# A change to a kernel

A Trainium2 kernel in Tile. Each change is traced through the code before it is run; then its result is given, and at the end why.

## The inputs

From the reference program:

~~~python
kernel_name = 'mk_recurrent_d2_jaxref_r8_4ca49e'
~~~

The reference program's inputs, by name, type and shape:

~~~text
L0_attn_x: float32 [2, 1024, 256]
L0_attn_W_Q: float32 [256, 256]
L0_attn_W_K: float32 [128, 256]
L0_attn_W_V: float32 [128, 256]
L0_attn_W_O: float32 [256, 256]
L0_ffn_lut: float32 [16]
L0_ffn_gate_idx: int32 [688, 256]
L0_ffn_up_idx: int32 [688, 256]
L0_ffn_down_idx: int32 [256, 688]
L1_attn_Wx: float32 [256, 256]
L1_attn_Ww: float32 [256, 256]
L1_attn_bw: float32 [256]
L1_attn_Wk: float32 [256, 256]
L1_attn_Wv: float32 [256, 256]
L1_attn_Wr: float32 [256, 256]
L1_attn_Wout: float32 [256, 256]
L1_attn_gamma: float32 [256]
L1_attn_beta: float32 [256]
L1_ffn_gate_w: float32 [8, 256]
L1_ffn_expert_gate: float32 [8, 176, 256]
L1_ffn_expert_up: float32 [8, 176, 256]
L1_ffn_expert_down: float32 [8, 256, 176]
L1_ffn_shared_gate: float32 [352, 256]
L1_ffn_shared_up: float32 [352, 256]
L1_ffn_shared_down: float32 [256, 352]
~~~

## The kernel

This version passes the check below. Parts that the changes do not touch are left out, as marked.

~~~python
import math
from contextlib import ExitStack
import numpy as np
import concourse.bass as bass
import concourse.tile as tile
from concourse import mybir
from concourse.bass import ts
from concourse._compat import with_exitstack
F32 = mybir.dt.float32
I32 = mybir.dt.int32
AF = mybir.ActivationFunctionType
ALU = mybir.AluOpType
AX = mybir.AxisListType
P = 128
B = 2
S = 1024
NT = B * S
NTC = NT // P
CPB = S // P
E = 256
KC = E // P
NBLK = NT // 512
BC = 512 // P
EPS = 1e-5
HD = 16
KV = 8
SLOT = 32
NQT = 4
HS = 24
INTER = 688
LUT = 16
F0 = [(i * P, min(P, INTER - i * P)) for i in range((INTER + P - 1) // P)]
NF0 = len(F0)
WLUT = 2 * KC * INTER + NF0 * E
NLEV = 7
HALF = P // 2
NH = 64
NE = 8
EI = 176
EH = EI // 2
SH_CH = 2 * EI
FS = [(i * P, min(P, SH_CH - i * P)) for i in range((SH_CH + P - 1) // P)]
NFS = len(FS)
NTILE = (2 * NT + NE * (P - 1)) // P
C_ID = 0
C_BEF = P
C_COL = 2 * P
C_TOK = 3 * P
C_TIL = C_TOK + NTC
# ... lines 50 to 53 left out
):
    with ExitStack() as st:
        att = st.enter_context(tc.tile_pool(name="att", bufs=1))
        att2 = st.enter_context(tc.tile_pool(name="att2", bufs=2))
        psum = bass.MemoryType.PSUM
        one = st.enter_context(tc.tile_pool(name="one", bufs=3, space=psum))
        ctxp = st.enter_context(tc.tile_pool(name="ctxp", bufs=1, space=psum))
        def bank(name):
            return one.tile([P, 512], F32, tag="one", name=name)
# ... lines 63 to 86 left out
        def stats(b, lo):
            mv = att.tile([P, BC, 2], F32, name=f"mv_a{b}_{lo}")
            for k in range(BC):
                bst = att2.tile([P, 6], F32, tag="bst", name=f"bst_a{b}_{lo + k}", bufs=4)
                nc.vector.bn_stats(bst, xs[:, b * CPB + lo + k, :])
                nc.vector.bn_aggr(mv[:, k, :], bst)
            rstd = att.tile([P, BC], F32, name=f"rstd_a{b}_{lo}")
            nc.scalar.activation(rstd, mv[:, :, 1], AF.Sqrt, bias=epst)
            nc.vector.reciprocal(rstd, rstd)
            for k in range(BC):
                mvs[b, lo + k] = mv[:, k, 0:1]
                rstds[b, lo + k] = rstd[:, k : k + 1]
# ... lines 99 to 161 left out
        LSTEP = WLUT // 8
        codes = {}
        def decode(piece, j):
            at = slice(piece * LSTEP, (piece + 1) * LSTEP)
            if j == 0:
                codes[piece] = att2.tile([P, LSTEP], I32, tag="idx", name=f"idx_{piece}")
                nc.sync.dma_start(codes[piece], idx_d[:, at])
            dst = wlut[:, at]
            if j:
                dst = att2.tile([P, LSTEP], F32, tag="pick", name=f"pick_{piece}_{j}", bufs=1)
            nc.gpsimd.tensor_scalar(
                dst, codes[piece], float(j), lut[:, j : j + 1], ALU.is_equal, ALU.mult
            )
            if j:
# ... lines 176 to 182 stand in the diff
            for c in range(BC):
                nc.tensor.transpose(ps[:, ts(c, P)], qns[b][:, T, BC * h + c], ident)
            qT = att2.tile([P, 512], F32, tag=tag, name=f"{tag}_{g}_{h}")
            nc.scalar.copy(qT, ps)
            qTs[tag, g, h] = qT
        def largest(n, pair, apart=False):
            g, u = divmod(n, 16)
            b, T = divmod(g, NQT)
            c, half = divmod(u, 2)
            if (g, c) not in tops:
                tops[g, c] = att2.tile([P, 2, 4], F32, tag="top", name=f"top_{g}_{c}", bufs=4)
# ... lines 194 to 196 left out
                ps = big.tile([P, 2, 512], F32, tag="big", name=f"mx_{n}_{pair}")
                banks = [ps[:, k, :] for k in range(2)]
            qT = qTs["qTa", g, c // BC]
            for k in range(2):
                i = 2 * pair + k
                at = slice(SLOT * i, SLOT * (i + 1))
# ... lines 203 to 237 left out
        def gather(n):
# ... lines 239 to 244 left out
            if k == 0:
                cxs[g, h] = ctxp.tile([P, 512], F32, tag="cx", name=f"cx_{g}_{h}")
# ... lines 247 to 259 left out
        def divide(g, h):
            b, T = divmod(g, NQT)
            if b not in ctxs:
                ctxs[b] = att.tile([P, CPB, E], F32, tag="ctx", name=f"ctx_{b}")
            ps = bank(f"ctp_{g}_{h}")
            ct = cts.pop((g, h))
            for c in range(BC):
                nc.tensor.transpose(ps[:, ts(c, P)], ct[:, ts(c, P)], ident)
            psv = ps.rearrange("p (c i d) -> p c i d", c=BC, i=4)
            rd = att2.tile([P, BC, 4, 1], F32, tag="rd", name=f"rd_{g}_{h}")
            nc.vector.reciprocal(rd, psv[:, :, :, HD : HD + 1])
            nc.vector.tensor_tensor(
                ctxs[b][:, ts(h, BC), ts(T, 4 * HD)].rearrange("p c (i d) -> p c i d", i=4),
                psv[:, :, :, 0:HD],
# ... lines 274 to 286 stand in the diff
                    po[:, 0:E], cT[:, kc, :], wo[:, kc, :], start=(kc == 0), stop=(kc == KC - 1)
                )
            nc.scalar.copy(s_sb[:, t, :], po[:, 0:E])
        stats(0, 0)
        for c in range(BC):
            norm(0, c)
        turn_x(0, 0)
        stats(0, BC)
# ... lines 295 to 310 left out
        fill, proj = [], []
# ... lines 312 to 323 left out
        def top(pair, apart=False):
# ... lines 325 to 331 left out
            "g01 w20 w21 m1 g31 w23 w22 m0 g11 w02 w33 m0 g20 w31 w00 m1 m1 w01 w30 w11 m1 w10"
            " w03 m0 w12 m0 w13 w32"
        ).split()
        PERIODS = UNITS // 4
        beside = None
# ... lines 337 to 343 stand in the diff
                elif op[0] == "m":
                    top(int(op[1]))
                elif op[0] == "g":
                    gather(4 * (r - int(op[2])) + int(op[1]))
                if op == "m1" and q == 15:
                    for _ in range(4):
                        if decodes:
# ... lines 351 to 359 stand in the diff
            if half < 2 * GROUPS:
# ... lines 361 to 374 stand in the diff
                if f:
                    f.pop(0)()
@with_exitstack
def two_layer_kernel(
    ctx: ExitStack,
    tc: tile.TileContext,
    x_d,
    wqkv_d,
    wo_d,
# ... lines 384 to 389 stand in the diff
    gate_d,
    wgu_d,
    wd_d,
    wgs_d,
    wds_d,
    cst_d,
    msk_d,
    out_d,
):
    nc = tc.nc
    ctx.enter_context(tc.manual_schedule())
    pers = ctx.enter_context(tc.tile_pool(name="pers", bufs=1))
    small = ctx.enter_context(tc.tile_pool(name="small", bufs=2))
    hbm = ctx.enter_context(tc.tile_pool(name="hbm", bufs=1, space=bass.MemoryType.DRAM))
    def bank2(name):
        return big.tile([P, 2, 512], F32, tag="big", name=name)
    def bank1(name):
        return acc.tile([P, 512], F32, tag="acc", name=name)
    xs = pers.tile([P, NTC, E], F32, name="xs")
# ... lines 409 to 413 left out
    ident = cst[:, C_ID : C_ID + P]
    before = cst[:, C_BEF : C_BEF + P]
    cols = cst[:, C_COL : C_COL + P]
    tokid = cst[:, C_TOK : C_TOK + NTC]
    firsts = cst[:, C_TIL : C_TIL + NTILE + 1]
# ... lines 419 to 421 left out
    xnT = pers.tile([P, KC, NT], F32, name="xnT")
    s_sb = pers.tile([P, NTC, E], F32, name="s_sb")
# ... lines 424 to 428 left out
        ps = bank2(name)
        for kc in range(KC):
# ... lines 431 to 433 left out
    def merge(*streams):
        order = sorted(
            ((k + 0.5) / len(st), i, k) for i, st in enumerate(streams) for k in range(len(st))
        )
        for _, i, k in order:
            streams[i][k]()
    big = ctx.enter_context(tc.tile_pool(name="big", bufs=2, space=bass.MemoryType.PSUM))
    ffw = ctx.enter_context(ExitStack())
    wpool = ffw.enter_context(tc.tile_pool(name="ffw", bufs=1, side="right"))
# ... lines 443 to 445 left out
    wd0 = wlut[:, 2 * KC * INTER :].rearrange("p (k f) -> p k f", k=NF0)
    hT0 = {}
    def gate_up0(n, f, which):
        if f == 0 and which == 0:
            hT0[n] = pool0[0].tile([P, NF0, 512], F32, tag="hT", name=f"h0_{n}")
        lo, sz = F0[f]
        if which == 0:
            hT0["ps"] = bank2(f"gu0_{n}_{f}")
        ps = hT0["ps"]
        w = (wg0, wu0)[which]
        for kc in range(KC):
            nc.tensor.matmul(
                ps[:sz, which, :],
                w[:, kc, lo : lo + sz],
                xnT[:, kc, ts(n, 512)],
                start=(kc == 0),
                stop=(kc == KC - 1),
            )
        if which == 1:
# ... lines 465 to 474 stand in the diff
            lambda n=n, f=f, w=w: gate_up0(n, f, w)
# ... lines 476 to 525 stand in the diff
            st = small.tile([P, 6], F32, tag="bst", name=f"bst_{name}_{k}", bufs=4)
            nc.vector.bn_stats(st, src)
            nc.vector.bn_aggr(mv[:, k, :], st)
        sd = small.tile([P, BC], F32, tag="sd", name=f"sd_{name}")
        nc.scalar.activation(sd, mv[:, :, 1], AF.Sqrt, bias=epst)
# ... lines 531 to 538 stand in the diff
            xn = small.tile([P, E], F32, tag="xn", name=f"xn1_{t}", bufs=4)
            normalize(xn, xs[:, t, :], mv[:, k, 0:1], rstd[:, k : k + 1])
            nc.sync.dma_start(xn_h[ts(t, P), :], xn)
            rows.append(xn)
        xrows[n] = rows
        mv2, _, rstd2 = stats(rows, f"c{n}")
        mean = moe.tile([P, BC], F32, name=f"mean2_{n}")
        nc.vector.tensor_tensor(mean, mv2[:, :, 0], sd, ALU.mult)
        nc.vector.tensor_tensor(mean, mean, mv[:, :, 0], ALU.add)
        scale = moe.tile([P, BC], F32, name=f"scale2_{n}")
        nc.vector.tensor_tensor(scale, rstd, rstd2, ALU.mult)
        means2[n], scales2[n] = mean, scale
    def turn1(n):
        ps = transpose_block(xrows.pop(n), f"x1Tp_{n}")
        nc.scalar.copy(xnT[:, :, ts(n, 512)], ps)
    def logits(n):
        ps = bank1(f"logits_{n}")
        psv = ps[:, 0 : BC * NE].rearrange("p (t e) -> p t e", e=NE)
        for k in range(BC):
            for kc in range(KC):
                nc.tensor.matmul(
                    psv[:, k, :],
                    xnT[:, kc, ts(n * BC + k, P)],
                    gate[:, kc, :],
                    start=(kc == 0),
                    stop=(kc == KC - 1),
                )
        nc.vector.tensor_copy(pl[:, ts(n, BC), :], psv)
# ... lines 567 to 601 stand in the diff
            for kc in range(KC):
                nc.tensor.matmul(
                    ps[:sz, which, :],
                    wgs[:, kc, which * SH_CH + lo : which * SH_CH + lo + sz],
                    xnT[:, kc, ts(n, 512)],
                    start=(kc == 0),
                    stop=(kc == KC - 1),
# ... lines 609 to 772 stand in the diff
        xg = mt.tile([P, E], F32, tag="xg", name=f"xg_{i}", bufs=3)
        nc.gpsimd.indirect_dma_start(
            out=xg[:],
            out_offset=None,
            in_=xn_h[:, :],
            in_offset=bass.IndirectOffsetOnAxis(ap=who[:, i : i + 1], axis=0),
        )
        tiles["x", i] = xg
    def turn_x(i):
        ps = bank1(f"xgT_{i}")
        xg = tiles.pop(("x", i))
        for kc in range(KC):
# ... lines 785 to 788 left out
    def gate_up(i):
        e = nc.tensor.value_load(what[0:1, i : i + 1], min_val=0, max_val=NE - 1)
        tiles["e", i] = e
        ps = bank1(f"gue_{i}")
        xT = tiles.pop(("xT", i))
        for kc in range(KC):
# ... lines 795 to 801 left out
        sg = mt.tile([P, EI], F32, tag="sge", name=f"sge_{i}")
        nc.scalar.activation(sg, ps[:, 0:EI], AF.Silu)
        nc.vector.tensor_tensor(sg, sg, ps[:, EI : 2 * EI], ALU.mult)
        tiles["h", i] = sg
    def turn_h(i):
        ps = bank1(f"hgT_{i}")
        h = tiles.pop(("h", i))
# ... lines 809 to 815 stand in the diff
        e, hT = tiles.pop(("e", i)), tiles.pop(("hT", i))
        for k in range(2):
            nc.tensor.matmul(
                ps[:, 0:E],
                hT[:, k, :],
                wd[:, k, bass.ds(e * E, E)],
# ... lines 822 to 827 left out
    def experts():
        steps = []
# ... lines 830 to 836 left out
        return steps
    def collect(t):
        for k in range(2):
            yk = mt.tile([P, E], F32, tag=f"yk{k}", name=f"yk_{t}_{k}", bufs=YB)
            nc.gpsimd.indirect_dma_start(
                out=yk[:],
                out_offset=None,
                in_=y_h[:, :],
# ... lines 845 to 891 stand in the diff
        rows = []
        for k in range(BC):
            t = n * BC + k
            x2 = small.tile([P, E], F32, tag="xn", name=f"x2_{t}", bufs=4)
            normalize(x2, xs[:, t, :], means2[n][:, k : k + 1], scales2[n][:, k : k + 1])
            rows.append(x2)
        B_[n, "rows"] = rows
    def turn2(n):
# ... lines 900 to 916 stand in the diff
                nc.tensor.matmul(
                    pp[:, m, :],
                    wt[:, kc, ts(m, P)],
                    B_[n, "x"][:, kc, :],
                    start=(kc == 0),
                    stop=(kc == KC - 1),
                )
        bufs = 2 if what_ == "k" else 1
        dst = rec.tile([P, KC, 512], F32, tag=f"{what_}T", name=f"{what_}T_{n}", bufs=bufs)
        if what_ == "a":
            for m in range(KC):
                nc.scalar.activation(
                    dst[:, m, :], pp[:, m, :], AF.Sigmoid, bias=nbw[:, m : m + 1], scale=-1.0
                )
        elif what_ == "r":
            nc.scalar.activation(dst, pp, AF.Sigmoid)
        else:
            nc.scalar.copy(dst, pp)
        B_[n, what_] = dst
    def values(n, k):
        if k == 0:
            B_[n, "v"] = rec2.tile([P, BC, E], F32, tag="v", name=f"v_{n}")
        pp = bank1(f"vp_{n}_{k}")
        ppv = pp.rearrange("p (k d) -> p k d", k=2)
        for k2 in range(2):
            for kc in range(KC):
# ... lines 943 to 949 stand in the diff
        nc.scalar.copy(B_[n, "v"][:, k : k + 2, :], ppv)
    def inputs(n):
        return (
            [lambda: rows2(n), lambda: turn2(n)]
            + [lambda q=q: project(n, q) for q in "ark"]
            + [lambda k=k: values(n, k) for k in range(0, BC, 2)]
        )
    def diagonal(n, m):
        if m == 0:
            for par in range(2):
                at = half(par)
                nc.vector.tensor_tensor(rd[at, par], B_[n, "r"][at], B_[n, "a"][at], ALU.mult)
        ps = bank2(f"dia_{n}_{m}")
        psv = ps.rearrange("p a (c s) -> p a c s", c=BC)
        for c in range(BC):
            for par in range(2):
                at = half(par)
# ... lines 967 to 979 left out
    def level(n, lev):
# ... lines 981 to 989 left out
        ps = bank2(f"lev_{n}_{lev}")
        psv = ps.rearrange("p h (c a s) -> p (h c) a s", c=BC, a=2)
# ... lines 992 to 1005 left out
        for par in range(2):
            nc.vector.tensor_tensor(
                rv[:, par, :, 1, :],
                rv[:, par, :, 1, :],
                dec[:, :, 0:1].to_broadcast([P, q, m]),
                ALU.mult,
            )
        nc.vector.tensor_tensor(
# ... lines 1014 to 1019 stand in the diff
            .rearrange("p (n s) -> p n s", s=m)
            .unsqueeze(1)
            .to_broadcast([P, 16, nb, m]),
            ps.rearrange("p h (q n s) -> p (h q) n s", n=nb, s=m),
# ... lines 1024 to 1062 left out
    def reads(n):
        v = B_[n, "v"]
        py = bank2(f"y_{n}")
        pyv = py.rearrange("p m (c s) -> p m c s", c=BC)
        for c in range(BC):
# ... lines 1068 to 1077 left out
            for m in range(KC):
                for par in range(2):
                    at = half(par)
# ... lines 1081 to 1087 left out
        yT = rec.tile([P, KC, 512], F32, tag="yT", name=f"yT_{n}")
        nc.scalar.copy(yT, py)
        B_[n, "y"] = yT
    def result(n, k):
        po = bank1(f"s1_{n}_{k}")
        pov = po.rearrange("p (k d) -> p k d", k=2)
        for k2 in range(2):
            for m in range(KC):
# ... lines 1096 to 1102 stand in the diff
        nc.scalar.copy(s_sb[:, n * BC + k : n * BC + k + 2, :], pov)
    def recur(n):
        return (
            [lambda m=m: diagonal(n, m) for m in range(KC)]
            + [lambda lev=lev: level(n, lev) for lev in range(NLEV)]
# ... lines 1108 to 1144 stand in the diff
def _qkv_rows():
    q = np.empty((2, 2 * KV, 8), np.int64)
    k = np.empty((2, KV, 8), np.int64)
    for half in range(2):
        for dd in range(8):
            d = 8 * half + dd
            for hs in range(2 * KV):
                T, i = divmod(hs, 4)
# ... lines 1153 to 1158 left out
def _constants():
    f = np.float32
    pos = np.arange(S, dtype=f)
# ... lines 1162 to 1171 left out
    msk = np.zeros((P, NLEV, HALF), np.int32)
# ... lines 1173 to 1177 left out
def _arrays(i):
# ... lines 1179 to 1185 left out
    wo = _chunks(i["L0_attn_W_O"][:, rows].T, KC)
    down0 = np.zeros((NF0 * P, E), i["L0_ffn_down_idx"].dtype)
    down0[:INTER] = i["L0_ffn_down_idx"].T
    idx = np.concatenate(
        [
            _chunks(i["L0_ffn_gate_idx"].T, KC).reshape(P, -1),
            _chunks(i["L0_ffn_up_idx"].T, KC).reshape(P, -1),
            _chunks(down0, NF0).reshape(P, -1),
# ... lines 1194 to 1202 stand in the diff
    ds = np.zeros((NFS * P, E), np.float32)
    ds[:SH_CH] = i["L1_ffn_shared_down"].T
    down = i["L1_ffn_expert_down"].reshape(NE, E, 2, EH).transpose(3, 2, 0, 1)
    rope, cst, msk = _constants()
    arrays = {
        "x": i["L0_attn_x"].reshape(NT, E),
        "wqkv": _chunks(wqkv, KC),
        "wo": wo,
# ... lines 1211 to 1216 stand in the diff
        "gate": _chunks(i["L1_ffn_gate_w"].T, KC),
        "wgu": _chunks(gu.reshape(NE * 2 * EI, E).T, KC),
        "wd": down.reshape(EH, 2, NE * E),
        "wgs": _chunks(gs.T, KC),
        "wds": _chunks(ds, NFS),
        "cst": cst,
        "msk": msk,
    }
    return {f"in_{n}": np.ascontiguousarray(a) for n, a in arrays.items()}
def kernel(**inputs):
# ... lines 1227 to 1230 left out
    args = [
        nc.dram_tensor(n, a.shape, mybir.dt.from_np(a.dtype), kind="ExternalInput").ap()
# ... lines 1233 to 1239 left out
~~~

## The check

Each version is built for the chip and then run in the instruction-level simulator with its race detector on. The run must end, and the outputs must be finite and agree with the reference within bounds. A version can fail by a data race, a semaphore race, a deadlock, NaN or inf, wrong values, a read of memory that it has not written, or a refusal by the build. The simulator fills memory that was never written with NaN and refuses most reads of bytes that still belong to an earlier tile. Tile gives a tile its slot at its first write; tiles of one tag take their slots in the order in which the code first writes them, while other ready work may be reordered; a deadlock over slots is found when the kernel is built. The race detector takes semaphore waits and drains, with what follows from them, as order. Queue order serves between TensorE's matmuls and transposes, except in the row-tile case below; on another engine it does not order a compute instruction's write after an earlier compute instruction's read, whatever the distance. It also counts as data races, when nothing orders them, two engines on one PSUM bank and 32-partition quadrant, reads included; two matmuls from different row tiles of one tiling mode into one bank and quadrant; and two Pool instructions in which different Q7 cores both read or both write the same 16 partitions, the cores being counted from each operand's start partition. A wait on an engine's compute instruction covers its earlier compute instructions. Most reads of SBUF or PSUM bytes last written under another tensor's name are refused, padding included.

## Change 1, to the kernel above

~~~diff
--- before.py
+++ after.py
@@ -176,7 +176,12 @@
                 nc.gpsimd.tensor_tensor(wlut[:, at], wlut[:, at], dst, ALU.add)
         GROUPS = B * NQT
         UNITS = 16 * GROUPS
-        qTs, tops, es, cxs, cts, ctxs = {}, {}, {}, {}, {}, {}
+        qTs, tops, es, cxs, cts, ctxs, cTs = {}, {}, {}, {}, {}, {}, {}
+        def projections(b):
+            return [lambda: turn_c(b, 0)] + [
+                lambda c=c: (turn_c(b, c + 1) if c + 1 < CPB else None, project(b, c))
+                for c in range(CPB)
+            ]
         def turn_q(g, h, tag):
             b, T = divmod(g, NQT)
             ps = bank(f"{tag}p_{g}_{h}")
@@ -274,13 +279,17 @@
                 rd.to_broadcast([P, BC, 4, HD]),
                 ALU.mult,
             )
-        def project(b, c):
+        def turn_c(b, c):
             t = b * CPB + c
             ps = bank(f"cTp_{t}")
             for kc in range(KC):
                 nc.tensor.transpose(ps[:, ts(kc, P)], ctxs[b][:, c, ts(kc, P)], ident)
             cT = att2.tile([P, KC, P], F32, tag="cT", name=f"cT_{t}")
             nc.scalar.copy(cT, ps[:, 0:E].rearrange("p (k s) -> p k s", k=KC))
+            cTs[t] = cT
+        def project(b, c):
+            t = b * CPB + c
+            cT = cTs.pop(t)
             po = bank(f"so_{t}")
             for kc in range(KC):
                 nc.tensor.matmul(
@@ -337,7 +346,7 @@
         for r in range(PERIODS + 1):
             last = r == PERIODS
             if not ahead[1] and beside is None:
-                beside = tail()
+                beside = tail(bank)
             for q, op in enumerate(ORDER):
                 if op[0] == "w" and not last:
                     weigh(4 * r + int(op[1]), int(op[2]))
@@ -351,9 +360,8 @@
                             decode(*decodes.pop(0))
                     if fill:
                         fill.pop(0)()
-                    for f in proj[:2]:
-                        f()
-                    del proj[:2]
+                if proj and q in (3, 8, 14, 20):
+                    proj.pop(0)()
                 if beside and q in (2, 6, 11, 15, 20, 24):
                     beside.pop(0)()
             half = (r + 1) // 2 if r % 2 else (r + 4) // 2
@@ -361,14 +369,13 @@
                 turn_q(half // 2, half % 2, "qTb" if r % 2 else "qTa")
             if fill:
                 fill.pop(0)()
-            for f in proj[:2]:
-                f()
-            del proj[:2]
+            if proj:
+                proj.pop(0)()
             if r >= 2 and r % 2 == 0:
                 g, h = divmod(r // 2 - 1, 2)
                 divide(g, h)
                 if h == 1 and g % NQT == NQT - 1:
-                    proj += [lambda b=g // NQT, c=c: project(b, c) for c in range(CPB)]
+                    proj += projections(g // NQT)
         assert not (fill or decodes)
         while proj or beside:
             for f in (proj, beside):
@@ -384,6 +391,7 @@
     rope_d,
     lut_d,
     idx_d,
+    fold_d,
     w1_d,
     gb_d,
     bw_d,
@@ -465,10 +473,26 @@
             sg = pool0[0].tile([P, 512], F32, tag="sg", name=f"sg0_{n}_{f}")
             nc.scalar.activation(sg[:sz], ps[:sz, 0, :], AF.Silu)
             nc.vector.tensor_tensor(hT0[n][:sz, f, :], sg[:sz], ps[:sz, 1, :], ALU.mult)
+    def down0(n, k, bank):
+        t = n * BC + k
+        po = bank(f"d0_{t}")
+        for f, (lo, sz) in enumerate(F0):
+            nc.tensor.matmul(
+                po[:, 0:E],
+                hT0[n][:sz, f, ts(k, P)],
+                wd0[:sz, f, :],
+                start=(f == 0),
+                stop=(f == NF0 - 1),
+            )
+        g = pool0[0].tile([P, E], F32, tag="g", name=f"g0_{t}")
+        nc.scalar.activation(g, po[:, 0:E], AF.Silu)
+        sgt = pool0[0].tile([P, E], F32, tag="sgt", name=f"sgt0_{t}")
+        nc.gpsimd.tensor_tensor(sgt, s_sb[:, t, :], g, ALU.mult)
+        nc.gpsimd.tensor_tensor(xs[:, t, :], xs[:, t, :], sgt, ALU.add)
     EARLY = 2
     pool0 = []
     seq0 = ExitStack()
-    def tail():
+    def tail(bank):
         seq0.close()
         pool0.append(ffw.enter_context(tc.tile_pool(name="ff0", bufs=2, side="right")))
         return [
@@ -476,50 +500,34 @@
             for n in range(EARLY)
             for f in range(NF0)
             for w in range(2)
-        ]
+        ] + [lambda n=n, k=k: down0(n, k, bank) for n in range(EARLY) for k in range(BC)]
     b0 = seq0.enter_context(tc.tile_pool(name="b0", bufs=1, side="right"))
     attention(
         nc, tc, big, b0, small, xs, xnT, s_sb, wlut, ident, epst, wqkv_d, rope_d, lut_d, idx_d, wo_d, tail
     )
     acc = ctx.enter_context(tc.tile_pool(name="acc", bufs=4, space=bass.MemoryType.PSUM))
     moe = ctx.enter_context(tc.tile_pool(name="moe", bufs=1))
+    w1 = moe.tile([P, KC, 4, E], F32, name="w1")
+    nc.sync.dma_start(w1, w1_d)
+    gb = moe.tile([P, 2, KC], F32, name="gb")
+    nc.sync.dma_start(gb, gb_d)
+    bw = moe.tile([P, KC], F32, name="bw")
+    nc.sync.dma_start(bw, bw_d)
     gate = moe.tile([P, KC, NE], F32, name="gate")
     nc.sync.dma_start(gate, gate_d)
-    wgs = moe.tile([P, KC, 2 * SH_CH], F32, name="wgs")
-    nc.sync.dma_start(wgs, wgs_d)
+    msk = moe.tile([P, NLEV, HALF], I32, name="msk")
+    nc.sync.dma_start(msk, msk_d)
     wds = moe.tile([P, NFS, E], F32, name="wds")
     nc.sync.dma_start(wds, wds_d)
-    wgu = moe.tile([P, KC, NE * 2 * EI], F32, name="wgu")
-    nc.sync.dma_start(wgu, wgu_d)
-    wd = moe.tile([EH, 2, NE * E], F32, name="wd")
-    nc.sync.dma_start(wd, wd_d)
-    gb = moe.tile([P, 2, KC], F32, name="gb")
-    nc.sync.dma_start(gb, gb_d)
-    w1 = moe.tile([P, KC, 6, E], F32, name="w1")
-    nc.sync.dma_start(w1, w1_d)
-    bw = moe.tile([P, KC], F32, name="bw")
-    nc.sync.dma_start(bw, bw_d)
-    msk = moe.tile([P, NLEV, HALF], I32, name="msk")
-    nc.sync.dma_start(msk, msk_d)
     pl = moe.tile([P, NTC, NE], F32, name="lg")
-    ff0 = pool0[0]
+    rec = ctx.enter_context(tc.tile_pool(name="rec", bufs=1))
+    rec2 = ctx.enter_context(tc.tile_pool(name="rec2", bufs=2))
+    keep = ctx.enter_context(tc.tile_pool(name="keep", bufs=1))
+    rtp = ctx.enter_context(ExitStack())
+    shp = rtp.enter_context(tc.tile_pool(name="shp", bufs=1))
+    wgs = shp.tile([P, KC, 2 * SH_CH], F32, name="wgs")
+    nc.sync.dma_start(wgs, wgs_d)
     xrows, means2, scales2 = {}, {}, {}
-    def down0(n, k):
-        t = n * BC + k
-        po = bank1(f"d0_{t}")
-        for f, (lo, sz) in enumerate(F0):
-            nc.tensor.matmul(
-                po[:, 0:E],
-                hT0[n][:sz, f, ts(k, P)],
-                wd0[:sz, f, :],
-                start=(f == 0),
-                stop=(f == NF0 - 1),
-            )
-        g = ff0.tile([P, E], F32, tag="g", name=f"g0_{t}")
-        nc.scalar.activation(g, po[:, 0:E], AF.Silu)
-        sgt = ff0.tile([P, E], F32, tag="sgt", name=f"sgt0_{t}")
-        nc.gpsimd.tensor_tensor(sgt, s_sb[:, t, :], g, ALU.mult)
-        nc.gpsimd.tensor_tensor(xs[:, t, :], xs[:, t, :], sgt, ALU.add)
     def stats(rows, name):
         mv = small.tile([P, BC, 2], F32, tag="mv", name=f"mv_{name}")
         for k, src in enumerate(rows):
@@ -531,8 +539,11 @@
         rstd = small.tile([P, BC], F32, tag="rstd", name=f"rstd_{name}")
         nc.vector.reciprocal(rstd, sd)
         return mv, sd, rstd
+    first = {}
+    def measure1(n):
+        first[n] = stats([xs[:, n * BC + k, :] for k in range(BC)], f"b{n}")
     def norm1(n):
-        mv, sd, rstd = stats([xs[:, n * BC + k, :] for k in range(BC)], f"b{n}")
+        mv, sd, rstd = first.pop(n)
         rows = []
         for k in range(BC):
             t = n * BC + k
@@ -567,35 +578,13 @@
     def pair0(n, f):
         gate_up0(n, f, 0)
         gate_up0(n, f, 1)
-    for n in range(NBLK):
-        for k in range(BC):
-            down0(n, k)
-        if n + 1 < NBLK:
-            more = [lambda f=f: pair0(n + 2, f) for f in range(NF0)] if n + 2 < NBLK else []
-            norm1(n)
-            for f, step in enumerate(more):
-                step()
-                if f == 2:
-                    turn1(n)
-                if f == 3:
-                    logits(n)
-            if not more:
-                turn1(n)
-                logits(n)
-    norm1(NBLK - 1)
-    ffw.close()
-    rec = ctx.enter_context(tc.tile_pool(name="rec", bufs=1))
-    rec2 = ctx.enter_context(tc.tile_pool(name="rec2", bufs=2))
-    keep = ctx.enter_context(tc.tile_pool(name="keep", bufs=1))
-    shp = ctx.enter_context(tc.tile_pool(name="shp", bufs=1))
-    hS = {}
-    def total(t):
-        n, k = divmod(t, BC)
-        lo = n * 512 + k % 2 * E
-        return xnT[:, k // 2, lo : lo + E]
+    hS = keep.tile([P, 2, 512], F32, name="hS")
+    hS2 = keep.tile([FS[2][1], NBLK, 512], F32, name="hS2")
+    def middle(n, f):
+        if f == 2:
+            return hS2[:, n, :]
+        return xnT[:, f, ts(n - 1, 512)] if n else hS[:, f, :]
     def gate_up_s(n, f):
-        if f == 0:
-            hS[n] = shp.tile([P, NFS, 512], F32, tag="hS", name=f"hS_{n}")
         lo, sz = FS[f]
         ps = bank2(f"gus_{n}_{f}")
         for which in range(2):
@@ -609,164 +598,162 @@
                 )
         sg = shp.tile([P, 512], F32, tag="sgs", name=f"sgs_{n}_{f}")
         nc.scalar.activation(sg[:sz], ps[:sz, 0, :], AF.Silu)
-        nc.vector.tensor_tensor(hS[n][:sz, f, :], sg[:sz], ps[:sz, 1, :], ALU.mult)
-    def down_s(n, k):
-        po = bank1(f"ds_{n}_{k}")
-        for k2 in range(2):
-            for f, (lo, sz) in enumerate(FS):
-                nc.tensor.matmul(
-                    po[:, ts(k2, E)],
-                    hS[n][:sz, f, ts(k + k2, P)],
-                    wds[:sz, f, :],
-                    start=(f == 0),
-                    stop=(f == NFS - 1),
-                )
-        nc.scalar.copy(xnT[:, k // 2, ts(n, 512)], po)
-    def shared(n):
-        return [lambda f=f: gate_up_s(n, f) for f in range(NFS)] + [
-            lambda k=k: down_s(n, k) for k in range(0, BC, 2)
-        ]
-    rtp = ctx.enter_context(ExitStack())
-    rt_pool = rtp.enter_context(tc.tile_pool(name="route", bufs=1))
-    rt_two = rtp.enter_context(tc.tile_pool(name="route2", bufs=2))
+        nc.vector.tensor_tensor(middle(n, f)[:sz], sg[:sz], ps[:sz, 1, :], ALU.mult)
     RS = [P, NTC, NE]
-    def wide(ap):
-        return ap.unsqueeze(2).to_broadcast(RS)
-    def rt(name, shape=RS):
-        return rt_pool.tile(shape, F32, name=name)
     wts = keep.tile([P, 2, NTC], F32, name="wts")
     places = keep.tile([P, NTC, 2], I32, name="places")
     who = keep.tile([P, NTILE], I32, name="who")
     what = keep.tile([P, NTILE], I32, name="what")
     prow = prio.unsqueeze(1).to_broadcast(RS)
-    mx, sm, pr = rt("mx", [P, NTC]), rt("sm", [P, NTC]), rt("pr")
-    eq, left = rt("eq"), rt("left")
-    tops = [rt(f"top{k}", [P, NTC]) for k in range(2)]
-    hots = [rt(f"hot{k}") for k in range(2)]
-    both, all1 = rt("both"), rt("all1", [P, P])
-    pad0, pad1 = rt("pad0", [P, 8 + NTC, NE]), rt("pad1", [P, 8 + NTC, NE])
-    begun = rt("begun", [P, NE, NTC])
-    ends = [rt(f"ends{k}", [P, 4 + NE]) for k in range(2)]
-    nt, base = rt("nt", [P, NE]), rt("base")
-    pos, slot = rt("pos", [P, NTC, 2]), rt("slot", [P, NTC, 2])
-    past, owner = rt("past", [P, 2 * NTC, NTILE + 1]), rt("owner", [P, NTILE, NE])
-    inside, from_ = rt("inside", [P, 2 * NTC, NTILE]), rt("from", [P, NTILE])
-    def route_probs():
-        nc.gpsimd.memset(all1, 1.0)
-        nc.gpsimd.memset(pad0, 0.0)
-        nc.gpsimd.memset(pad1, 0.0)
-        for k in range(2):
-            nc.gpsimd.memset(ends[k], 0.0)
-        nc.vector.tensor_reduce(mx, pl, AX.X, ALU.max)
-        nc.vector.tensor_tensor(pl, pl, wide(mx), ALU.subtract)
-        nc.scalar.activation(pl, pl, AF.Exp)
-        nc.vector.tensor_reduce(sm, pl, AX.X, ALU.add)
-        nc.vector.reciprocal(sm, sm)
-        nc.vector.tensor_tensor(pr, pl, wide(sm), ALU.mult)
-    def route_top(k):
-        src = left if k else pr
-        first = rt(f"first{k}", [P, NTC])
-        nc.vector.tensor_reduce(tops[k], src, AX.X, ALU.max)
-        nc.vector.tensor_tensor(eq, src, wide(tops[k]), ALU.is_equal)
-        nc.vector.tensor_tensor(eq, eq, prow, ALU.mult)
-        nc.vector.tensor_reduce(first, eq, AX.X, ALU.max)
-        nc.vector.tensor_tensor(hots[k], eq, wide(first), ALU.is_equal)
-        if k == 0:
-            nc.vector.scalar_tensor_tensor(left, hots[k], -2.0, pr, ALU.mult, ALU.add)
-        else:
-            nc.vector.tensor_tensor(both, hots[0], hots[1], ALU.add)
-    def route_weights():
-        den = rt("den", [P, NTC])
-        nc.vector.tensor_tensor(den, tops[0], tops[1], ALU.add)
-        nc.vector.tensor_scalar(den, den, 1e-20, None, ALU.add)
-        nc.vector.reciprocal(den, den)
-        for k in range(2):
-            nc.vector.tensor_tensor(wts[:, k, :], tops[k], den, ALU.mult)
-    def route_rank():
-        flat = both.rearrange("p c e -> p (c e)")
-        ps = bank1("rank")
-        nc.tensor.matmul(ps[:, 0:P], before, flat, start=True, stop=True)
-        nc.tensor.matmul(ps[:, P : 2 * P], all1, flat, start=True, stop=True)
-        psv = ps[:, 0 : 2 * P].rearrange("p (a c e) -> p a c e", a=2, e=NE)
-        nc.vector.tensor_copy(pad0[:, 8:, :], psv[:, 1])
-        src, dst = pad0, pad1
+    def wide(ap):
+        return ap.unsqueeze(2).to_broadcast(RS)
+    def route():
+        rt_pool = rtp.enter_context(tc.tile_pool(name="route", bufs=1))
+        rt_two = rtp.enter_context(tc.tile_pool(name="route2", bufs=2))
+        ops = []
+        def rt(name, shape=RS):
+            return rt_pool.tile(shape, F32, name=name)
+        def do(f, *args):
+            ops.append(lambda: f(*args))
+        v = nc.vector
+        mx, sm, pr = rt("mx", [P, NTC]), rt("sm", [P, NTC]), rt("pr")
+        eq, left = rt("eq"), rt("left")
+        tops = [rt(f"top{k}", [P, NTC]) for k in range(2)]
+        firsts_ = [rt(f"first{k}", [P, NTC]) for k in range(2)]
+        hots = [rt(f"hot{k}") for k in range(2)]
+        both, all1 = rt("both"), rt("all1", [P, P])
+        pads = [rt(f"pad{k}", [P, 8 + NTC, NE]) for k in range(2)]
+        begun = eq.rearrange("p c e -> p (c e)").rearrange("p (e c) -> p e c", e=NE)
+        ends = [rt(f"ends{k}", [P, 4 + NE]) for k in range(2)]
+        nt, base, den = rt("nt", [P, NE]), left, rt("den", [P, NTC])
+        pos, slot = rt("pos", [P, NTC, 2]), rt("slot", [P, NTC, 2])
+        past = rt("past", [P, 2 * NTC, NTILE + 1])
+        owner = past.rearrange("p c t -> p (c t)")[:, 0 : NTILE * NE].rearrange(
+            "p (t e) -> p t e", e=NE
+        )
+        inside, from_ = rt("inside", [P, 2 * NTC, NTILE]), rt("from", [P, NTILE])
+        for a, value in [(all1, 1.0)] + [(a, 0.0) for a in pads + ends]:
+            nc.gpsimd.memset(a, value)
+        do(v.tensor_reduce, mx, pl, AX.X, ALU.max)
+        do(v.tensor_tensor, pl, pl, wide(mx), ALU.subtract)
+        do(nc.scalar.activation, pl, pl, AF.Exp)
+        do(v.tensor_reduce, sm, pl, AX.X, ALU.add)
+        do(v.reciprocal, sm, sm)
+        do(v.tensor_tensor, pr, pl, wide(sm), ALU.mult)
+        for k, src in enumerate((pr, left)):
+            do(v.tensor_reduce, tops[k], src, AX.X, ALU.max)
+            do(v.tensor_tensor, eq, src, wide(tops[k]), ALU.is_equal)
+            do(v.tensor_tensor, eq, eq, prow, ALU.mult)
+            do(v.tensor_reduce, firsts_[k], eq, AX.X, ALU.max)
+            do(v.tensor_tensor, hots[k], eq, wide(firsts_[k]), ALU.is_equal)
+            if k == 0:
+                do(v.scalar_tensor_tensor, left, hots[k], -2.0, pr, ALU.mult, ALU.add)
+        do(v.tensor_tensor, both, hots[0], hots[1], ALU.add)
+        psv = {}
+        def rank():
+            flat = both.rearrange("p c e -> p (c e)")
+            ps = bank1("rank")
+            nc.tensor.matmul(ps[:, 0:P], before, flat, start=True, stop=True)
+            nc.tensor.matmul(ps[:, P : 2 * P], all1, flat, start=True, stop=True)
+            psv[0] = ps[:, 0 : 2 * P].rearrange("p (a c e) -> p a c e", a=2, e=NE)
+        do(rank)
+        do(lambda: v.tensor_copy(pads[0][:, 8:, :], psv[0][:, 1]))
+        src, dst = pads
         for step in (1, 2, 4, 8):
-            nc.vector.tensor_tensor(
-                dst[:, 8:, :], src[:, 8:, :], src[:, 8 - step : 8 + NTC - step, :], ALU.add
+            do(
+                v.tensor_tensor,
+                dst[:, 8:, :],
+                src[:, 8:, :],
+                src[:, 8 - step : 8 + NTC - step, :],
+                ALU.add,
             )
             src, dst = dst, src
-        nc.vector.tensor_tensor(
+        do(
+            v.tensor_tensor,
             begun,
             src[:, 8 + NTC - 1, :].unsqueeze(2).to_broadcast([P, NE, NTC]),
             firsts[:, 0:NTC].unsqueeze(1).to_broadcast([P, NE, NTC]),
             ALU.is_gt,
         )
-        nc.vector.tensor_reduce(nt, begun, AX.X, ALU.add)
-        nc.vector.tensor_scalar(ends[0][:, 4:], nt, float(P), None, ALU.mult)
+        do(v.tensor_reduce, nt, begun, AX.X, ALU.add)
+        do(v.tensor_scalar, ends[0][:, 4:], nt, float(P), None, ALU.mult)
         e0, e1 = ends
         for step in (1, 2, 4):
-            nc.vector.tensor_tensor(
-                e1[:, 4:], e0[:, 4:], e0[:, 4 - step : 4 + NE - step], ALU.add
-            )
+            do(v.tensor_tensor, e1[:, 4:], e0[:, 4:], e0[:, 4 - step : 4 + NE - step], ALU.add)
             e0, e1 = e1, e0
-        nc.vector.tensor_tensor(base, src[:, 7 : 7 + NTC, :], psv[:, 0], ALU.add)
-        nc.vector.tensor_tensor(
-            base, base, e0[:, 3 : 3 + NE].unsqueeze(1).to_broadcast(RS), ALU.add
+        do(lambda: v.tensor_tensor(base, src[:, 7 : 7 + NTC, :], psv[0][:, 0], ALU.add))
+        do(
+            v.tensor_tensor,
+            base,
+            base,
+            e0[:, 3 : 3 + NE].unsqueeze(1).to_broadcast(RS),
+            ALU.add,
         )
         for k in range(2):
-            nc.vector.tensor_tensor(eq, hots[k], base, ALU.mult)
-            nc.vector.tensor_reduce(pos[:, :, k], eq, AX.X, ALU.add)
-        nc.vector.tensor_copy(places, pos)
-        nc.vector.tensor_tensor(
+            do(v.tensor_tensor, eq, hots[k], base, ALU.mult)
+            do(v.tensor_reduce, pos[:, :, k], eq, AX.X, ALU.add)
+        flat = pos.rearrange("p c k -> p (c k)")
+        shape = [P, 2 * NTC, NTILE + 1]
+        do(
+            v.tensor_tensor,
+            past,
+            flat.unsqueeze(2).to_broadcast(shape),
+            firsts.unsqueeze(1).to_broadcast(shape),
+            ALU.is_ge,
+        )
+        do(v.tensor_reduce, slot.rearrange("p c k -> p (c k)"), past, AX.X, ALU.add)
+        do(v.tensor_scalar, slot, slot, -1.0, -float(P), ALU.add, ALU.mult)
+        do(v.tensor_tensor, slot, slot, pos, ALU.add)
+        do(v.tensor_tensor, inside, past[:, :, 0:NTILE], past[:, :, 1 : NTILE + 1], ALU.subtract)
+        do(
+            v.tensor_tensor,
+            inside.rearrange("p (c k) t -> p c (k t)", k=2),
+            inside.rearrange("p (c k) t -> p c (k t)", k=2),
+            tokid.unsqueeze(2).to_broadcast([P, NTC, 2 * NTILE]),
+            ALU.mult,
+        )
+        at, whop = {}, []
+        def match(c):
+            at[c] = rt_two.tile([P, 2, P], F32, tag="at", name=f"at_{c}")
+            v.tensor_tensor(
+                at[c],
+                slot[:, c, :].unsqueeze(2).to_broadcast([P, 2, P]),
+                cols.unsqueeze(1).to_broadcast([P, 2, P]),
+                ALU.is_equal,
+            )
+        def ids(c):
+            if c == 0:
+                whop.append(bank1("who"))
+            for k in range(2):
+                nc.tensor.matmul(
+                    whop[0][:, 0:NTILE],
+                    at[c][:, k, :],
+                    inside[:, 2 * c + k, :],
+                    start=(c == 0 and k == 0),
+                    stop=(c == NTC - 1 and k == 1),
+                )
+        for c in range(NTC + 1):
+            if c < NTC:
+                do(match, c)
+            if c:
+                do(ids, c - 1)
+        do(lambda: v.tensor_copy(who, whop[0][:, 0:NTILE]))
+        do(
+            v.tensor_tensor,
             owner,
             firsts[:, 0:NTILE].unsqueeze(2).to_broadcast([P, NTILE, NE]),
             e0[:, 4:].unsqueeze(1).to_broadcast([P, NTILE, NE]),
             ALU.is_ge,
         )
-        nc.vector.tensor_reduce(from_, owner, AX.X, ALU.add)
-        nc.vector.tensor_scalar(what, from_, float(NE - 1), None, ALU.min)
-    def route_tiles():
-        flat = pos.rearrange("p c k -> p (c k)")
-        shape = [P, 2 * NTC, NTILE + 1]
-        nc.vector.tensor_tensor(
-            past,
-            flat.unsqueeze(2).to_broadcast(shape),
-            firsts.unsqueeze(1).to_broadcast(shape),
-            ALU.is_ge,
-        )
-        nc.vector.tensor_reduce(slot.rearrange("p c k -> p (c k)"), past, AX.X, ALU.add)
-        nc.vector.tensor_scalar(slot, slot, -1.0, -float(P), ALU.add, ALU.mult)
-        nc.vector.tensor_tensor(slot, slot, pos, ALU.add)
-        nc.vector.tensor_tensor(
-            inside, past[:, :, 0:NTILE], past[:, :, 1 : NTILE + 1], ALU.subtract
-        )
-        nc.vector.tensor_tensor(
-            inside.rearrange("p (c k) t -> p c (k t)", k=2),
-            inside.rearrange("p (c k) t -> p c (k t)", k=2),
-            tokid.unsqueeze(2).to_broadcast([P, NTC, 2 * NTILE]),
-            ALU.mult,
-        )
-    whop = []
-    def route_ids(c):
-        if c == 0:
-            whop.append(bank1("who"))
-        at = rt_two.tile([P, 2, P], F32, tag="at", name=f"at_{c}", bufs=3)
-        nc.vector.tensor_tensor(
-            at,
-            slot[:, c, :].unsqueeze(2).to_broadcast([P, 2, P]),
-            cols.unsqueeze(1).to_broadcast([P, 2, P]),
-            ALU.is_equal,
-        )
+        do(v.tensor_reduce, from_, owner, AX.X, ALU.add)
+        do(v.tensor_scalar, what, from_, float(NE - 1), None, ALU.min)
+        do(v.tensor_copy, places, pos)
+        do(v.tensor_tensor, den, tops[0], tops[1], ALU.add)
+        do(v.tensor_scalar, den, den, 1e-20, None, ALU.add)
+        do(v.reciprocal, den, den)
         for k in range(2):
-            nc.tensor.matmul(
-                whop[0][:, 0:NTILE],
-                at[:, k, :],
-                inside[:, 2 * c + k, :],
-                start=(c == 0 and k == 0),
-                stop=(c == NTC - 1 and k == 1),
-            )
-        if c == NTC - 1:
-            nc.vector.tensor_copy(who, whop[0][:, 0:NTILE])
+            do(v.tensor_tensor, wts[:, k, :], tops[k], den, ALU.mult)
+        return ops
     tiles = {}
     YB = 4
     def fetch(i):
@@ -809,7 +796,7 @@
         for k in range(2):
             nc.tensor.transpose(ps[:EH, ts(k, P)], h[:, ts(k, EH)], ident)
         hT = mt.tile([EH, 2, P], F32, tag="hTe", name=f"hTe_{i}")
-        nc.vector.tensor_copy(hT, ps[:EH, 0 : 2 * P].rearrange("p (k s) -> p k s", k=2))
+        nc.scalar.copy(hT, ps[:EH, 0 : 2 * P].rearrange("p (k s) -> p k s", k=2))
         tiles["hT", i] = hT
     def down(i):
         ps = bank1(f"dne_{i}")
@@ -845,47 +832,65 @@
                 in_offset=bass.IndirectOffsetOnAxis(ap=places[:, t, k : k + 1], axis=0),
             )
             tiles["y", t, k] = yk
+    def weights(t):
+        dg = mt.tile([P, 2, P], F32, tag="dg", name=f"dg_{t}")
+        for k in range(2):
+            nc.scalar.activation(dg[:, k, :], ident, AF.Copy, scale=wts[:, k, t : t + 1])
+        tiles["dg", t] = dg
     def combine(t):
-        g = total(t)
+        n, c = divmod(t, BC)
+        po = bank1(f"sum_{t}")
+        for f, (lo, sz) in enumerate(FS):
+            nc.tensor.matmul(
+                po[:, 0:E],
+                middle(n, f)[:sz, ts(c, P)],
+                wds[:sz, f, :],
+                start=(f == 0),
+                stop=False,
+            )
+        dg = tiles.pop(("dg", t))
         for k in range(2):
-            nc.vector.scalar_tensor_tensor(
-                g, tiles.pop(("y", t, k)), wts[:, k, t : t + 1], g, ALU.mult, ALU.add
-            )
-        nc.scalar.activation(g, g, AF.Silu)
+            nc.tensor.matmul(
+                po[:, 0:E], dg[:, k, :], tiles.pop(("y", t, k)), start=False, stop=(k == 1)
+            )
+        g = mt.tile([P, E], F32, tag="g", name=f"g1_{t}")
+        nc.scalar.activation(g, po[:, 0:E], AF.Silu)
         o = mt.tile([P, E], F32, tag="o", name=f"o_{t}")
         nc.vector.tensor_tensor(o, s_sb[:, t, :], g, ALU.mult)
         nc.vector.tensor_tensor(o, o, xs[:, t, :], ALU.add)
         nc.sync.dma_start(out_d[ts(t, P), :], o)
-    def combines(lo, hi):
-        steps = [lambda: collect(0), lambda: collect(1)] if lo == 0 else []
-        for t in range(lo, hi):
+    def combines():
+        steps = [lambda t=t: (collect(t), weights(t)) for t in range(2)]
+        for t in range(NTC):
             if t + 2 < NTC:
-                steps.append(lambda t=t: collect(t + 2))
+                steps.append(lambda t=t: (collect(t + 2), weights(t + 2)))
             steps.append(lambda t=t: combine(t))
         return steps
     nbw = rec.tile([P, KC], F32, name="nbw")
     wxw = rec.tile([P, KC, E], F32, name="wxw")
     zero = rec.tile([P, KC, NH], F32, name="zero")
     rd = rec.tile([P, 2, KC, 512], F32, name="rd")
+    fold = rd.rearrange("p a r s -> p (a r s)").rearrange("p (k f d) -> p k f d", k=KC, d=E)
+    nc.sync.dma_start(fold[:, :, 0:2, :], fold_d)
     w = rec.tile([P, BC, KC, 2, P], F32, name="w")
     B_ = {}
     last = {}
     def rec_setup():
         nc.vector.tensor_scalar(nbw, bw, -1.0, None, ALU.mult)
         nc.vector.memset(zero, 0.0)
-        nc.gpsimd.memset(rd, 0.0)
         ps = bank1("wxwp")
         psv = ps.rearrange("p (k d) -> p k d", k=KC)
         for kc in range(KC):
             for k in range(KC):
                 nc.tensor.matmul(
                     psv[:, kc, :],
-                    w1[:, k, 0, ts(kc, P)],
-                    w1[:, k, 4, :],
+                    fold[:, k, 0, ts(kc, P)],
+                    fold[:, k, 1, :],
                     start=(k == 0),
                     stop=(k == KC - 1),
                 )
         nc.scalar.copy(wxw, psv)
+        nc.gpsimd.memset(rd, 0.0)
     def half(par):
         return slice(64 * par, 64 * (par + 1))
     def rows2(n):
@@ -900,17 +905,16 @@
         ps = transpose_block(B_.pop((n, "rows")), f"x2Tp_{n}")
         x2T = rec.tile([P, KC, 512], F32, tag="x2T", name=f"x2T_{n}")
         for kc in range(KC):
-            nc.vector.tensor_scalar(
+            nc.scalar.activation(
                 x2T[:, kc, :],
                 ps[:, kc, :],
-                gb[:, 0, kc : kc + 1],
-                gb[:, 1, kc : kc + 1],
-                ALU.mult,
-                ALU.add,
+                AF.Identity,
+                bias=gb[:, 1, kc : kc + 1],
+                scale=gb[:, 0, kc : kc + 1],
             )
         B_[n, "x"] = x2T
     def project(n, what_):
-        wt = {"a": wxw, "r": w1[:, :, 1, :], "k": w1[:, :, 2, :]}[what_]
+        wt = {"a": wxw, "r": w1[:, :, 0, :], "k": w1[:, :, 1, :]}[what_]
         pp = bank2(f"{what_}p_{n}")
         for m in range(KC):
             for kc in range(KC):
@@ -943,7 +947,7 @@
                 nc.tensor.matmul(
                     ppv[:, k2, :],
                     B_[n, "x"][:, kc, ts(k + k2, P)],
-                    w1[:, kc, 3, :],
+                    w1[:, kc, 2, :],
                     start=(kc == 0),
                     stop=(kc == KC - 1),
                 )
@@ -1014,6 +1018,16 @@
             kv[:, :, 0, :], kv[:, :, 0, :], dec[:, :, 1:2].to_broadcast([P, q, m]), ALU.mult
         )
         nb = HALF // m
+        if nb <= 2:
+            for j in range(nb):
+                at = slice(2 * m * j, 2 * m * j + m)
+                nc.scalar.copy(
+                    w[at].rearrange("p c r a s -> p (c r a) s")[
+                        :, :, 2 * m * j + m : 2 * m * (j + 1)
+                    ],
+                    ps[at].rearrange("p h (q n s) -> p (h q) n s", n=nb, s=m)[:, :, j, :],
+                )
+            return
         nc.vector.copy_predicated(
             w.rearrange("p c r a (n h s) -> p (c r a) n h s", h=2, s=m)[:, :, :, 1, :],
             msk[:, lev, :]
@@ -1096,7 +1110,7 @@
                 nc.tensor.matmul(
                     pov[:, k2, :],
                     B_[n, "y"][:, m, ts(k + k2, P)],
-                    w1[:, m, 5, :],
+                    w1[:, m, 3, :],
                     start=(m == 0),
                     stop=(m == KC - 1),
                 )
@@ -1108,37 +1122,55 @@
             + [lambda: turn_k(n), lambda: states(n), lambda: reads(n)]
             + [lambda k=k: result(n, k) for k in range(0, BC, 2)]
         )
-    steps = shared(0) + shared(1)
-    steps.pop(0)()
-    steps.pop(0)()
+    def pair0(n, f):
+        gate_up0(n, f, 0)
+        gate_up0(n, f, 1)
+    def second(n):
+        return [lambda k=k: down0(n, k, bank1) for k in range(BC)]
+    def firsts1(n):
+        return [
+            lambda: measure1(n),
+            lambda: norm1(n),
+            lambda: turn1(n),
+            lambda: logits(n),
+        ]
+    main = [lambda f=f: pair0(2, f) for f in range(NF0)] + second(2)
+    main += [lambda f=f: pair0(3, f) for f in range(NF0)] + second(3)
+    early = firsts1(0)
+    early[2:2] = [rec_setup]
+    early += inputs(0)[:2] + firsts1(1) + inputs(0)[2:]
+    blk, third = recur(0), firsts1(2)
+    early += blk[:4]
+    for k in range(4):
+        early += [third[k], blk[4 + k]]
+    early += blk[8:9]
+    rest = blk[9:]
+    merge(main, early)
+    measure1(NBLK - 1)
+    rest.pop(0)()
+    norm1(NBLK - 1)
+    ffw.close()
+    late = ctx.enter_context(tc.tile_pool(name="late", bufs=1, side="right"))
+    wgu = late.tile([P, KC, NE * 2 * EI], F32, name="wgu")
+    nc.sync.dma_start(wgu, wgu_d)
+    wd = late.tile([EH, 2, NE * E], F32, name="wd")
+    nc.sync.dma_start(wd, wd_d)
+    gus = [lambda n=n, f=f: gate_up_s(n, f) for n in range(NBLK) for f in range(NFS)]
+    rest.pop(0)()
+    gus.pop(0)()
     turn1(NBLK - 1)
-    steps.pop(0)()
+    rest.pop(0)()
+    gus.pop(0)()
     logits(NBLK - 1)
-    rec_setup()
-    ids = [lambda c=c: route_ids(c) for c in range(NTC)]
-    merge(
-        [
-            route_probs,
-            lambda: route_top(0),
-            lambda: route_top(1),
-            route_weights,
-            route_rank,
-            route_tiles,
-        ],
-        steps,
-    )
-    merge(ids, inputs(0))
+    merge(route(), gus[:3] + rest + gus[3:] + inputs(1))
     rtp.close()
     mt = ctx.enter_context(tc.tile_pool(name="mt", bufs=2))
     ex = experts()
-    third = (len(ex) + 2) // 3
-    for n in range(NBLK):
-        beside = ex[n * third : (n + 1) * third]
-        if n + 1 < NBLK:
-            merge(recur(n), beside, inputs(n + 1))
-        else:
-            merge(recur(n), shared(2) + shared(3), combines(0, 2 * BC))
-    for step in combines(2 * BC, NTC):
+    cuts = [0, len(ex) * 3 // 10, len(ex) * 6 // 10, len(ex)]
+    for n in range(1, NBLK):
+        beside = ex[cuts[n - 1] : cuts[n]]
+        merge(recur(n), beside, inputs(n + 1) if n + 1 < NBLK else [])
+    for step in combines():
         step()
 def _chunks(w, n):
     return np.ascontiguousarray(w.reshape((n, P) + w.shape[1:]).swapaxes(0, 1))
@@ -1194,9 +1226,8 @@
         ],
         axis=1,
     )
-    w1 = np.stack(
-        [i["L1_attn_Wx"].T] + [i[f"L1_attn_{n}"] for n in ("Wr", "Wk", "Wv", "Ww", "Wout")], axis=1
-    )
+    fold = np.stack([i["L1_attn_Wx"].T, i["L1_attn_Ww"]], axis=1)
+    w1 = np.stack([i[f"L1_attn_{n}"] for n in ("Wr", "Wk", "Wv", "Wout")], axis=1)
     gb = np.stack([i["L1_attn_gamma"].reshape(KC, P).T, i["L1_attn_beta"].reshape(KC, P).T], 1)
     gu = np.stack([i["L1_ffn_expert_gate"], i["L1_ffn_expert_up"]], axis=1)
     gs = np.concatenate([i["L1_ffn_shared_gate"], i["L1_ffn_shared_up"]], axis=0)
@@ -1211,6 +1242,7 @@
         "rope": rope,
         "lut": np.broadcast_to(i["L0_ffn_lut"][None, :], (P, LUT)),
         "idx": idx,
+        "fold": _chunks(fold, KC),
         "w1": _chunks(w1, KC),
         "gb": gb,
         "bw": i["L1_attn_bw"].reshape(KC, P).T,
~~~

### Trace

1. Hunks in order.
- Attention: `project` is split into `turn_c` and `project` through `cTs`, tag `cT`, pool `att2`.
- `beside = tail(bank)`. `proj` is popped at four q slots and at period end.
- `down0` moves up and takes `bank`. `tail` gains 8 `down0` steps.
- Pools `rec`, `rec2`, `keep`, `shp` open before `ffw` closes. `w1` shrinks to 4 matrices. `wgu` and `wd` move to `late`, right side.
- `measure1` is split from `norm1`. `hS`/`hS2`/`middle` replace `down_s`.
- `route()` becomes a list of ops, with `begun`, `base` and `owner` as views.
- hT copy moves to ScalarE. `weights` adds tag `dg`. `combine` accumulates in PSUM.
- `fold` is a view of `rd`. x2T goes to ScalarE. `level` gets a branch for `nb <= 2`.
- Main schedule and host arrays change.

2. `projections`: step 0 is turn_c(0), then (turn_c(1), project(0)), and so on to (None, project(7)). `cT` has 2 slots; turn_c(2) follows project(0), which popped cT_0. At most two are alive. Each `bank` is read within its own helper, against 3 slots. Closed.

3. Is s_sb written before `down0` in attention reads it? Blocks 0 and 1 are t = 0..7, batch 0. `divide(3,1)` runs at r//2-1 = 7, r = 16, then 9 steps are queued. Five pops a period finish them in r = 18. `tail` has 24 gate steps at 6 a period, so `down0` starts four periods after the tail. If the tail starts at r = 14 or later this holds. The start depends on `ahead[1]`, whose lines are left out.

4. Is wd0 decoded by then? wd0 is columns 2752..4287; LSTEP = 536, so it reaches piece 7. The loop decodes 4 a period; how many run before it is left out. The old placement read wd0 after attention, so this is a real new demand. The printed lines cannot decide it; open risk.

5. PSUM in attention: `one` 3 banks, `ctxp` 1, `big` 4, total 8. Later `acc` 4 and `big` 4, also 8.

6. hT slots (2): h0_0 and h0_1 come from the tail and are consumed by down0(0), down0(1) there. pair0(2,0) takes the slot of h0_0, with its readers already written. `main` runs pair0(2), second(2), pair0(3), second(3).

7. `merge(main, early)`: 20 main steps, and early is 5+2+4+5+4+8+1 = 29. measure1(2) is early index 20, key 20.5/29 = 0.707. The last down0(2) is main index 9, key 0.475. So xs block 2 is updated first. turn1(2) overwrites xnT block 2 after pair0(2,5), key 0.275. measure1(3) runs after the merge. Closed.

8. Tag `xn`, 4 slots: norm1(0) then turn1(0); rows2(0) then turn2(0); norm1(1) then turn1(1). No second group of four opens while one is held. `mv`/`sd`/`rstd`, 2 slots: one from measure1 and one inside norm1. Fits.

9. `rd` is 2*2*512 = 2048 floats, viewed as k=2, f=4, d=256. The DMA fills f = 0:2 from `_chunks(fold)`, shape (128, 2, 2, 256). rec_setup reads only those and then memsets `rd`, under the same tile name. rec_setup is early index 2, ahead of the first `project`. w1 indices become r 0, k 1, v 2, out 3, matching the stack. Closed by `nc.gpsimd.memset(rd, 0.0)` after the matmuls.

10. `level`: m = 64 gives rows 0:64, columns 64:128. m = 32 gives rows 0:32 with columns 32:64 and rows 64:96 with columns 96:128. The source view has h*q = 16, and w's (c r a) = 16. Start partitions 0 and 64 match between source and destination. The predicate form wrote h = 1 columns; `kv[:, :, 0, :]` with `rv[..., 1, :]` fits key rows of the first half. The mask contents are left out.

11. `middle`: gate_up_s(1,0) writes xnT block 0; all reads of block 0 by gate_up_s(0,*) and logits(0) come earlier. Block 3 is written by turn1(3) and read by gate_up_s(3,*), which writes block 2. FS[2] = (256, 96), and hS2 has 96 partitions. The results stay until `combine`, and nothing later turns x1 into xnT.

12. Route views: `begun` over `eq` is reduced into `nt` before `eq` is rewritten. `base` over `left` comes after left's last read. `owner` needs 312 of past's 1280 floats and is written after `inside` and `slot` have read past. The late-bound `src` in the base lambda is pads[0] after four swaps and is not rebound. `at`, 2 slots: match(2) follows ids(0). The rank bank is held over several ops and then the who bank; one of four `acc` slots each. All reads of wgs precede `rtp.close()`, since every `gus` step runs before the merge or in it.

13. `dg`: mt has bufs=2, yet weights(0), weights(1), weights(2) precede combine(0). Is that a slot deadlock? dg_2's write on ScalarE waits for the matmuls of combine(0). Those need the `middle(0, f)` tiles, dg_0, the y tiles, wds and a free `acc` bank, none produced behind dg_2 on ScalarE. No cycle among instructions: TensorE proceeds, dg_0 is released, ScalarE continues. It would hang if combine(0)'s matmuls needed work behind dg_2 on ScalarE, since under `tc.manual_schedule()` nothing written later on that engine passes the blocked write, while other engines go on. Stalls, not deadlock. yk has 4 slots for 3 alive.

14. `combine` numerics: start=True on the first shared matmul, one group on 128 partitions, stop on k = 1. diag(wts) times yk adds the weighted rows. s_sb and xs reads are unchanged. The ScalarE Identity with bias and scale pointers equals the former mult-add; a [P,1] pointer operand is legal by the Trainium skill's ScalarE page.

15. Space: right side 17152 + 32768 bytes before, 38912 for `late` after. The left side gains rec, keep and shp beside it. Large tiles in left-out lines of the recurrence prevent a total; visible ones come to about 185 to 195 KiB at the peaks, not far below 208.

16. No printed line yields a fault. The riskiest new accesses are wd0 in the early `down0`, undecided by printed lines, and the third `dg`, closed because combine(0)'s matmuls need nothing behind it. A pass is the forecast, with a space refusal or slot deadlock as the main alternatives.

Verdict before the run: it passes the check (chance of passing: 64 in 100).

### Result

The version passed the check. It also gave the right result on a Trainium2 chip.

## Why change 1 passed

A near version deadlocked:

~~~text
DeadlockException: Deadlock detected!
Tile ctx_1_3317 (needed by I-3325, InstTensorTensor from kernel.py::276) is waiting for a slot of tag 'ctx' of pool 'att' (bufs=1); all of that tag's slots are held by ctx_0_916.
Tile mx_87_0_3371 (needed by I-3372, InstMatmult from kernel.py::208) is waiting for a slot of tag 'big' of pool 'big' (bufs=2); all of that tag's slots are held by mx_86_0_3355, mx_86_1_3339.
If the tiles on a line above must be live at the same time, raise bufs= for their tag or give some of them another tag.
  line 1268, in kernel: with tile.TileContext(nc) as tc:
~~~

From that version to this one:

~~~diff
--- before.py
+++ after.py
@@ -361,6 +361,6 @@
                     if fill:
                         fill.pop(0)()
-                    if proj:
-                        proj.pop(0)()
+                if proj and q in (3, 8, 14, 20):
+                    proj.pop(0)()
                 if beside and q in (2, 6, 11, 15, 20, 24):
                     beside.pop(0)()
@@ -1139,5 +1139,5 @@
     early = firsts1(0)
     early[2:2] = [rec_setup]
-    early += firsts1(1)[:2] + inputs(0)[:2] + firsts1(1)[2:] + inputs(0)[2:]
+    early += inputs(0)[:2] + firsts1(1) + inputs(0)[2:]
     blk, third = recur(0), firsts1(2)
     early += blk[:4]
~~~

The easiest place to break is the single `ctx` slot in pool `att` (bufs=1). `divide` first writes batch 1's tile at r = 18 (r//2 - 1 = 8, so g = 4). By then every `turn_c(0, c)` must already have been issued, or TensorE must still be able to reach it while that write waits, because those transposes are the readers of `ctx_0`.

`divide(3, 1)` queues the nine steps at the end of r = 16, and step 7 holds the last reader, `turn_c(0, 7)`. Here `if proj and q in (3, 8, 14, 20):` gives four pops a period and the period end gives one. That makes five in r = 17 and five in r = 18, and the period-end pop stands before `divide`. Eight are needed and ten are available.

The near version popped once inside the `op == "m1" and q == 15` block and once at period end. That is four pops before `divide(4, 0)`, so `turn_c(0, 4)` to `turn_c(0, 7)` came after it. The message says exactly this: `ctx_1_3317`, needed by I-3325, waits while `ctx_0_916` holds the slot. The `mx_87_0_3371` line on tag `big` shows TensorE work stopped as well: `I-3372`, a matmul of `largest`, waits for a slot held by the two `mx_86` tiles. The missing `turn_c` transposes come later in the code, also on TensorE. That would close the circle if the readers of `mx_86` stand behind the blocked `divide`; those lines are left out. The diff's second hunk moves `inputs(0)[:2]` ahead of `firsts1(1)`, outside `attention`; the message names no tile of those steps.

The kernel before the change was protected by two `proj[:2]` sites, which gave four pops a period and eight for its eight `project` steps. The deciding rule, that the successor's first write waits until the slot's tile is released, comes from the message. A reader that comes later in the code is fatal only if it cannot run past the blocked write: `weights(2)` also precedes `combine(0)`, the reader of `dg_0`, and that passed.

The trace in hindsight. The forecast was right. What decided it was step 16's finding of no fault, yet the one-slot tag `ctx` was never tested. Step 2 checked `cT` and the `one` banks only. Step 3 had the needed count, "Five pops a period finish them in r = 18", but used it for `s_sb` and did not set it against `divide(4, 0)` in that same period.

Steps 3 and 4 rested on left-out lines for the tail's start and the decoding of `wd0`, and step 15 on a total that could not be formed. The build and run settle all three, and also the `dg` slot doubt of step 13.

To carry over. When a queue of readers is split or popped at a new rate, count the pops between the last write of a bufs=1 tile and the first write of its successor, and check that the last reader is issued before that write, or that neither that reader nor anything ahead of it on its engine waits on work behind the write.
